# A change to a kernel

A Trainium2 kernel in raw Bass. Each change is traced through the code before it is run; then its result is given, and at the end why.

## The inputs

From the reference program:

~~~python
kernel_name = 'mk_metaformer_d2_conv_nchw128_1a2163'
~~~

The reference program's inputs, by name, type and shape:

~~~text
x: float32 [4, 128, 64, 64]
L0_conv_gamma: float32 [128]
L0_conv_beta: float32 [128]
L0_conv_W_in: float32 [512, 128]
L0_conv_conv_w: float32 [256, 1, 4]
L0_conv_conv_b: float32 [256]
L0_conv_W_x: float32 [40, 256]
L0_conv_W_dt: float32 [256, 8]
L0_conv_b_dt: float32 [256]
L0_conv_A_log: float32 [256, 16]
L0_conv_D_skip: float32 [256]
L0_conv_W_out: float32 [128, 256]
L0_conv_W_p: float32 [128, 128]
L0_conv_b_p: float32 [128]
L0_conv_s1: float32 [1]
L0_conv_s2: float32 [1]
L0_ffn_router_w: float32 [128, 8]
L0_ffn_router_b: float32 [8]
L0_ffn_expert_w: float32 [8, 128, 128]
L0_ffn_expert_b: float32 [8, 128]
L1_conv_w_d: float32 [128, 128, 9]
L1_conv_b_d: float32 [128]
L1_conv_w_u: float32 [128, 128, 9]
L1_conv_b_u: float32 [128]
L1_conv_w_r: float32 [128, 128, 9]
L1_conv_b_r: float32 [128]
L1_conv_w_l: float32 [128, 128, 9]
L1_conv_b_l: float32 [128]
L1_ffn_sigma: float32 [16]
L1_ffn_phi: float32 [4096, 16]
L1_ffn_M_u: float32 [4, 3, 128, 128]
L1_ffn_M_phi_plus: float32 [4, 16, 128, 128]
L1_ffn_M_phi_minus: float32 [4, 16, 128, 128]
L1_ffn_log_weights: float32 [4]
L1_ffn_gumbel: float32 [4]
~~~

## The kernel

This version passes the check below. Parts that the changes do not touch are left out, as marked.

~~~python
from contextlib import ExitStack
import concourse.bass as bass
from concourse import mybir
F32 = mybir.dt.float32
F32R = mybir.dt.float32r
BF16 = mybir.dt.bfloat16
U32 = mybir.dt.uint32
ALU = mybir.AluOpType
ACT = mybir.ActivationFunctionType
AX = mybir.AxisListType
C = 128
IMG = 4
LEN = 4096
TOK = IMG * LEN
SIDE = 64
NT = 512
QUAD = 4 * NT
class Scope:
# ... lines 19 to 21 left out
    def sb(self, name, shape, dt=F32):
        return self.ctx.enter_context(self.nc.sbuf_tensor(f"{self.tag}_{name}", shape, dt))
    def ps(self, name, shape, dt=F32):
        return self.ctx.enter_context(self.nc.psum_tensor(f"{self.tag}_{name}", shape, dt))
    def sem(self, name):
        self.semaphores.append(self.nc.alloc_semaphore(f"{self.tag}_{name}"))
        return self.semaphores[-1]
# ... lines 29 to 33 left out
def load_stage(nc, tag, pairs):
    with ExitStack() as ctx:
# ... lines 36 to 39 left out
        def _(sp):
            for dst, src in pairs:
                sp.dma_start(dst, src).then_inc(moved, 16)
            sp.wait_ge(moved, 16 * len(pairs))
def layernorm_stage(nc, tag, consts, src, dst, scale, bias, gamma=None):
    GROUP = 4
    BLOCK = NT // 128
    ROUNDS = TOK // (GROUP * NT)
    STEPS = ROUNDS + 2
    MEANS = 3
    SPREADS = 3
    with ExitStack() as ctx:
# ... lines 52 to 145 left out
        def _(dve):
            def centre(m):
# ... lines 148 to 150 left out
                nc.vector.tensor_tensor(dst[:, cols(m)], src[:, cols(m)], mean_bank[:, m % MEANS],
                                        ALU.subtract).then_inc(centred, 1)
# ... lines 153 to 159 left out
            def scale_tile(m):
# ... lines 161 to 165 left out
                if gamma is None:
                    nc.vector.tensor_tensor(tile, tile, spread_bank[:, m % SPREADS], ALU.mult).then_inc(normed, 1)
                else:
                    nc.vector.scalar_tensor_tensor(out=tile, in0=tile, scalar=gamma, in1=spread_bank[:, m % SPREADS],
                                                   op0=ALU.mult, op1=ALU.mult).then_inc(normed, 1)
# ... lines 171 to 181 left out
INNER = 2 * C
STATES = 16
TAPS = 4
HIST = TAPS - 1
QUADS = 4
PARTS = 4
BLOCKS_OF_32 = INNER // 32
GROUPS = QUADS * BLOCKS_OF_32
TB = NT // C
ON_DVE = (0, 1)
ON_ACT = tuple(PARTS * t + part for part in (2, 3) for t in range(TB))
ACT_STEPS = ((0,), (1, 2), (3,), (4, 5), (6,), (7,), (), ())
# ... lines 194 to 202 stand in the diff
        u = s.sb("u", [C, 2, 2, NT])
        gate = s.sb("gate", [C, 2, 2, NT])
        dt = s.sb("dt", [C, 2, NT])
        dtu = s.sb("dtu", [C, 2, NT])
        x_dbl = s.sb("x_dbl", [C, NT])
        soft_pos = s.sb("soft_pos", [C, 2, NT])
        dt_rep = s.sb("dt_rep", [C, BLOCKS_OF_32, NT])
        decay = s.sb("decay", [C, DECAYS, NT])
        dtu_t = s.sb("dtu_t", [C, TB, INNER])
        b_t = s.sb("b_t", [C, 2, TB, STATES])
# ... lines 213 to 215 left out
        c_rep = s.sb("c_rep", [C, QUADS, NT])
# ... lines 217 to 222 left out
        front = s.ps("front", [C, 2, NT])
        misc = s.ps("misc", [C, NT])
        y_bank = s.ps("y_bank", [C, 2, NT])
        inject = s.ps("inject", [C, 3, NT])
        fronted = s.sem("fronted")
        front_step = s.sem("front_step")
        hist_ready = s.sem("hist_ready")
        misc_made = s.sem("misc_made")
        misc_read = s.sem("misc_read")
        corrected = s.sem("corrected")
        dt_part = s.sem("dt_part")
        dt_ready = s.sem("dt_ready")
        dtu_ready = s.sem("dtu_ready")
        dt_stored = s.sem("dt_stored")
        dt_loaded = [s.sem(f"dt_loaded{k}") for k in range(BLOCKS_OF_32)]
        prod_dve = s.sem("prod_dve")
        prod_act = s.sem("prod_act")
        injected = s.sem("injected")
        decayed = s.sem("decayed")
        scanned = s.sem("scanned")
# ... lines 243 to 250 stand in the diff
        masked = s.sem("masked")
        zeroed = s.sem("zeroed")
# ... lines 253 to 260 stand in the diff
        def tile_cols(i, tile):
            return bass.ds(i * (2 * NT) + (PAD + tile * NT), NT)
        def loop(engine):
# ... lines 264 to 269 stand in the diff
                sp.wait_ge(dt_stored, 16 * U + 16)
# ... lines 271 to 285 stand in the diff
                pe.wait_ge(skip_ready, V + 1)
                nc.tensor.matmul(front[:, 0], w["order"][:, q % 2], xh[:, tile_cols(i, q // 2)],
                                 start=True, stop=True).then_inc(fronted, 1)
            def front_conv(V, q, half, taps):
                if taps[0] == 0:
                    pe.wait_ge(front_step, STEPS * V + 1)
                    pe.wait_ge(hist_ready, V + 1)
                for j in taps:
                    mm = nc.tensor.matmul(front[:, half], conv_in[:, j, half * C:(half + 1) * C],
                                          x_in[:, q % 2, q // 2, j:j + NT],
                                          start=(j == 0), stop=(j == TAPS - 1), skip_group_check=True)
                if taps[-1] == TAPS - 1:
                    mm.then_inc(fronted, 1)
            def front_z(V, q, half):
                if half == 0:
                    pe.wait_ge(misc_read, MISC * V + 1)
                else:
                    pe.wait_ge(front_step, STEPS * V + 2)
                nc.tensor.matmul(front[:, 0] if half else misc[:], w["in"][:, INNER + half * C:INNER + (half + 1) * C],
                                 x_in[:, q % 2, q // 2, HIST:HIST + NT], start=True, stop=True).then_inc(fronted, 1)
            def front_x(V, q):
                pe.wait_ge(front_step, STEPS * V + 3)
# ... lines 308 to 327 stand in the diff
                    pe.wait_ge(dtu_ready, V + 1)
                for t in range(TB):
                    mm = nc.tensor.transpose(misc[:, C * t:C * (t + 1)], dtu[:, half, C * t:C * (t + 1)],
                                             consts["ident"][:])
                mm.then_inc(misc_made, 1)
            def make_inject(U, n):
                j, k = n // BLOCKS_OF_32, n % BLOCKS_OF_32
                if k == 0:
                    pe.wait_ge(prod_dve, DVE_PRODS * (QUADS * U + j + 1))
                    pe.wait_ge(prod_act, ACT_PRODS * (QUADS * U + j + 1))
                pe.wait_ge(scanned, GROUPS * U + ((7, 8, 6)[n] if n < 3 else n + 6))
                for t in range(TB):
# ... lines 340 to 358 stand in the diff
            pe.wait_ge(zeroed, 1)
            pe.wait_ge(prepared, 1)
            for half in range(2):
                for k in range(PARTS):
                    nc.tensor.matmul(y_bank[32 * k:32 * (k + 1), half], w["sum_sel"][:], h[:, k], start=True, stop=True,
                                     skip_group_check=True)
            front_order(0, 0, 0)
            for half in range(2):
                front_conv(0, 0, half, range(TAPS))
            for half in range(2):
# ... lines 369 to 380 stand in the diff
            make_inject(0, 0)
            make_inject(0, 1)
            with loop(mybir.EngineType.PE) as i:
                for q in range(4):
                    U, V = 4 * i + q, 4 * i + (q + 1)
                    vq, wq = (q + 1) % 4, (q + 2) % 4
                    wi = i + (q + 2) // 4
                    for n in range(GROUPS):
                        if n < GROUPS - 2:
# ... lines 390 to 426 stand in the diff
        @block.scalar
        def _(act):
            def act_order(V, q):
                act.wait_ge(fronted, 8 * V + 1)
                act.wait_ge(hist_ready, V + 1)
                nc.scalar.activation(x_in[:, q % 2, q // 2, HIST:HIST + NT], front[:, 0], ACT.Identity,
# ... lines 433 to 441 stand in the diff
                    nc.scalar.activation((u, gate)[k // 2][:, q % 2, k % 2], src, ACT.Silu,
                                         bias=bias).then_inc(front_step, 1)
# ... lines 444 to 450 stand in the diff
                nc.scalar.activation(b_t[:, q % 2], misc[:].rearrange("p (t r) -> p t r", t=TB)[:, :, 0:STATES],
                                     ACT.Copy).then_inc(misc_read, 1)
            def act_dt(V, first=False):
                if not first:
                    act.wait_ge(dt_ready, V)
                for half in range(2):
                    act.wait_ge(fronted, 8 * V + 7 + half)
                    bias = w["b_dt"][:, half:half + 1]
                    nc.scalar.activation(soft_pos[:, half], front[:, half], ACT.Relu, bias=bias).then_inc(front_step, 1)
                    act.wait_ge(front_step, STEPS * V + 7 + 2 * half)
                    nc.scalar.activation(front[:, half], front[:, half], ACT.Abs, bias=bias).then_inc(front_step, 1)
            def act_exp(V, first=False):
                act.wait_ge(front_step, STEPS * V + 10)
                nc.scalar.activation(front[:], front[:], ACT.Exp, scale=-1.0).then_inc(front_step, 1)
                act.wait_ge(front_step, STEPS * V + 11)
                if not first:
                    act.wait_ge(misc_made, MISC * V - MISC + T_AT[1] + 1)
# ... lines 468 to 478 stand in the diff
                    act.wait_ge(prod_dve, DVE_PRODS * QUADS * V)
                    act.wait_ge(prod_act, ACT_PRODS * QUADS * V)
                nc.scalar.activation(dtu_t[:, :, half * C:(half + 1) * C],
                                     misc[:].rearrange("p (t c) -> p t c", t=TB), ACT.Copy).then_inc(misc_read, 1)
            def make_prod(V, q, j, at):
                if at == ON_ACT[0]:
                    if j == 0:
                        act.wait_ge(misc_read, MISC * V + T_AT[1] + 2)
                    act.wait_ge(injected, BLOCKS_OF_32 * (QUADS * V + j + 1))
                t, part = at // PARTS, at % PARTS
                n = PARTS * j + part
                nc.scalar.activation(prod[:, j % 2, t, :, part], dtu_by_32[:, t], ACT.Identity,
                                     scale=b_t[:, q % 2, t, n:n + 1]).then_inc(prod_act, 1)
            def make_decay(U, n):
                j, k = n // BLOCKS_OF_32, n % BLOCKS_OF_32
                if j == 0:
                    act.wait_ge(dt_loaded[k], 64 * U + 64)
                act.wait_ge(scanned, GROUPS * U + ((7, 8, 3, 4, 5, 6)[n] if n < DECAYS else n + 3))
                nc.scalar.activation(decay[:, n % DECAYS], dt_rep[:, k], ACT.Exp,
                                     scale=neg_a[:, n:n + 1]).then_inc(decayed, 1)
            nc.scalar.activation(neg_a[:], neg_a[:], ACT.Exp).then_inc(a_ready, 1)
            act.wait_ge(zeroed, 1)
            act_order(0, 0)
            act_silu(0, 0, first=True)
            act_x(0, first=True)
            act_b(0, 0)
# ... lines 505 to 515 stand in the diff
            act.wait_ge(prepared, 1)
            for n in range(LEAD):
                make_decay(0, n)
            with loop(mybir.EngineType.Activation) as i:
                for q in range(4):
                    U, V = 4 * i + q, 4 * i + (q + 1)
                    vq, wq = (q + 1) % 4, (q + 2) % 4
                    for n in range(GROUPS):
                        if n < GROUPS - LEAD:
# ... lines 525 to 557 stand in the diff
                dst = x_in[:, q % 2, q // 2, 0:HIST]
                src = x_in[:, q % 2, 1 - q // 2, NT:NT + HIST]
                if first:
                    nc.vector.memset(dst, 0.0).then_inc(hist_ready, 1)
                    return
                dve.wait_ge(front_step, STEPS * (V - 1) + 1)
                if q // 2:
                    nc.vector.tensor_copy(dst, src).then_inc(hist_ready, 1)
                else:
                    nc.vector.tensor_scalar(dst, src, w["mask"][:, bass.ds(i, 1)], None,
                                            ALU.mult).then_inc(hist_ready, 1)
            def correct(V, first=False):
                dve.wait_ge(front_step, STEPS * V + 12)
                if not first:
# ... lines 572 to 577 stand in the diff
            def make_prod(V, q, j, part):
                if part == ON_DVE[0]:
                    if j == 0:
                        dve.wait_ge(misc_read, MISC * V + T_AT[1] + 2)
                    dve.wait_ge(injected, BLOCKS_OF_32 * (QUADS * V + j + 1))
                n = PARTS * j + part
                factor = b_t[:, q % 2, :, n:n + 1].unsqueeze(3).to_broadcast([C, TB, BLOCKS_OF_32, 32])
                nc.vector.tensor_tensor(prod[:, j % 2, :, :, part], dtu_by_32, factor, ALU.mult).then_inc(prod_dve, 1)
            def scan(U, n, v):
                b, k = n // PARTS, n % PARTS
                if k == 0:
                    dve.wait_ge(summed, 8 * U + ((2, 3, 1)[b] if b < 3 else b + 1))
                if n % 2 == 0:
                    dve.wait_ge(carried, 16 * U + (n // 2 + 1))
                dve.wait_ge(decayed, GROUPS * U + (n + 1))
# ... lines 593 to 606 stand in the diff
                if v == 0:
                    out = xh[:, tile_cols(i, (q - 1) // 2)]
                else:
                    dve.wait_ge(stored, 2 * i + q // 2 + 1)
                    out = skip[:]
                nc.vector.scalar_tensor_tensor(out=out, in0=x_in[:, v, p, HIST:HIST + NT],
                                               scalar=w["s"][:, v:v + 1], in1=front[:, 0],
                                               op0=ALU.mult, op1=ALU.add).then_inc(skip_ready, 1)
            for half in range(2):
                for j in range(TAPS):
# ... lines 617 to 619 left out
            nc.vector.tensor_scalar(neg_a[:], neg_a[:], -1.0, None, ALU.mult).then_inc(prepared, 1)
            for z in (x_in, h, u, gate, carry, skip, zero):
                nc.vector.memset(z[:], 0.0)
            nc.vector.memset(xh[:, 0:PAD], 0.0)
            nc.vector.memset(xh[:, PAD + TOK:], 0.0).then_inc(zeroed, 1)
            dve.wait_ge(zeroed, 1)
            dve.sem_inc(injected, 16)
            dve.sem_inc(scanned, 8)
            dve.sem_inc(weighed, 16)
            dve.sem_inc(carried, 32)
            dve.sem_inc(summed, 2)
# ... lines 631 to 641 stand in the diff
            with loop(mybir.EngineType.DVE) as i:
                for q in range(4):
                    U, V = 4 * i + q, 4 * i + (q + 1)
                    vq, wq = (q + 1) % 4, (q + 2) % 4
                    wi = i + (q + 2) // 4
                    if q < 2:
                        dve.wait_ge(carried, 16 * U + 16)
                        nc.vector.tensor_scalar(carry[:, q % 2], carry[:, q % 2], w["mask"][:, bass.ds(i, 1)],
                                                None, ALU.mult).then_inc(masked, 1)
                        dve.wait_ge(masked, 2 * i + q + 1)
                    for n in range(GROUPS):
                        scan(U, n, q % 2)
                        if n % 8 in (0, 3):
                            if n < 24:
                                make_prod(U, q, n // 8 + 1, ON_DVE[n % 8 // 3])
# ... lines 657 to 681 stand in the diff
                nc.gpsimd.tensor_tensor(carry[:, v, 2 * n:2 * n + 2], h[:, at:at + 2, NT - 1],
                                        zero[:].to_broadcast([C, 2]), ALU.add).then_inc(carried, 1)
# ... lines 684 to 717 stand in the diff
        s = Scope(nc, ctx, tag)
        bank = s.ps("bank", [C, 4, NT])
        bias = s.sb("bias", [C, 1])
# ... lines 721 to 726 left out
        def _(pe):
            nc.tensor.matmul(bank[:, 0, 0:1], w["w_p"][:], w["beta"][:], start=True, stop=True).then_inc(beta_ready, 1)
# ... lines 729 to 735 left out
        def _(dve):
            dve.sem_inc(added, 4)
            dve.wait_ge(beta_ready, 1)
            nc.vector.tensor_tensor(bias[:], bank[:, 0, 0:1], w["b_p"][:], ALU.add).then_inc(bias_ready, 1)
            dve.wait_ge(bias_ready, 1)
            with dve.Fori(0, TOK // QUAD) as i:
                for t in range(4):
                    dve.wait_ge(projected, 4 * i + t + 1)
                    tile = x[:, bass.ds(i * QUAD + t * NT, NT)]
                    nc.vector.scalar_tensor_tensor(out=tile, in0=bank[:, t], scalar=bias[:, 0:1], in1=tile,
                                                   op0=ALU.add, op1=ALU.add).then_inc(added, 1)
EXPERTS = 8
SUB = NT // 128
RING = 4
def experts_stage(nc, tag, consts, w, xn, x):
    with ExitStack() as ctx:
# ... lines 752 to 766 left out
        gated = s.sb("gated", [C, RING, NT])
# ... lines 768 to 789 left out
        def _(pe):
# ... lines 791 to 810 left out
            def expert(j, slot, e):
                pe.wait_ge(gated_ready, EXPERTS * j + e + RING + 1)
                nc.tensor.matmul(out_bank[:, slot], w["expert"][:, e], gated[:, e % RING],
                                 start=False, stop=(e == EXPERTS - 1), skip_group_check=True).then_inc(mixed, 1)
# ... lines 815 to 819 left out
            pe.sem_inc(mixed, RING)
            pe.sem_inc(turned, 1)
# ... lines 822 to 840 left out
        def _(act):
            def copy(i, slot):
                nc.scalar.activation(x_tile[:, slot], xn[:, bass.ds(i * 2 * NT + slot * NT, NT)],
                                     ACT.Copy).then_inc(copied, 1)
# ... lines 845 to 847 left out
            def gate_rows(j, slot):
                act.wait_ge(turned, j + 2)
                nc.scalar.activation(gates_t[:, slot], turn_bank[:], ACT.Copy).then_inc(gates_ready, 1)
# ... lines 851 to 861 left out
        def _(dve):
            def router(j, part, first=False):
                done = ROUTER * j
                lanes = [C, SUB, EXPERTS]
                if part == 0:
                    dve.wait_ge(routed, j + 1)
                    nc.vector.tensor_tensor(logits[:].rearrange("p k e -> p (k e)"), logit_bank[:, 0:SUB * EXPERTS],
                                            w["router_b"][:].rearrange("p k e -> p (k e)"), ALU.add).then_inc(step, 1)
                if part == 1:
# ... lines 871 to 873 left out
                    nc.vector.tensor_tensor(gap[:], best[:, :, 1], best[:, :, 0], ALU.subtract).then_inc(step, 1)
                    for k in range(SUB):
                        nc.vector.max_index(out=best_at[:, k], in_max=best[:, k], in_values=logits[:, k]).then_inc(step, 1)
                if part == 2:
# ... lines 878 to 880 left out
                    nc.vector.tensor_scalar(denom[:], ratio[:], 1.0, None, ALU.add).then_inc(step, 1)
                    dve.wait_ge(step, done + 12)
                    nc.vector.reciprocal(share[:, :, 0], denom[:]).then_inc(step, 1)
                    for r in range(2):
                        nc.vector.tensor_tensor(hot[:, r], w["index"][:].unsqueeze(1).to_broadcast(lanes),
                                                at[:, :, r:r + 1].to_broadcast(lanes), ALU.is_equal).then_inc(step, 1)
                    dve.wait_ge(step, done + 13)
                    nc.vector.tensor_tensor(share[:, :, 1], ratio[:], share[:, :, 0], ALU.mult).then_inc(step, 1)
                if part == 3:
                    dve.wait_ge(step, done + 16)
                    for r in range(2):
                        nc.vector.tensor_tensor(hot[:, r], hot[:, r], share[:, :, r:r + 1].to_broadcast(lanes),
                                                ALU.mult).then_inc(step, 1)
# ... lines 894 to 907 left out
            def gate(i, j, slot, e):
# ... lines 909 to 913 left out
            def add(i, j, slot):
# ... lines 915 to 918 left out
            part = [bias_part[:, p] for p in range(3)]
# ... lines 920 to 952 left out
def sweep_stage(nc, tag, w, a):
    with ExitStack() as ctx:
        s = Scope(nc, ctx, tag)
        run = s.sb("run", [C, 2, IMG, SIDE + 2 * EDGE])
        part = s.sb("part", [C, 2, IMG // 2 * SIDE])
# ... lines 958 to 976 left out
        def each_step(eng, k, do):
            d = PASSES[k][1]
            first = 1 if d > 0 else SIDE - 2
# ... lines 980 to 1037 left out
FILTERS = 16
# ... lines 1039 to 1234 left out
def forward_stage(nc, tag, w, turned_dram, uhat_dram):
    FREE = 32 * C
    with ExitStack() as ctx:
# ... lines 1238 to 1247 left out
        src = turned_dram.rearrange("(b p n) c -> p b (n c)", b=IMG, p=128)
# ... lines 1249 to 1350 left out
def spectral_stage(nc, tag, w, m_stack, phi_dram, uhat_dram, y_dram, yhat_dram):
    HALF = 64
# ... lines 1353 to 1355 left out
    PARTS = 2 * IMG
    with ExitStack() as ctx:
# ... lines 1358 to 1368 left out
        y_bank = s.ps("y_bank", [C, 2, 4, C])
# ... lines 1370 to 1391 left out
        def _(sp):
            def load_phi(i, n, h, first=False):
                if not first:
                    sp.wait_ge(built, BUILDS * (n - 1))
                src = phi_dram[bass.ds(i, 1)].rearrange("o q (r f) -> (o q) r f", r=2)[:, :, HALF * h:HALF * (h + 1)]
# ... lines 1397 to 1452 left out
        def _(pe):
            def apply(n, half, c):
# ... lines 1455 to 1460 left out
                for part in range(2):
                    for tile in range(4):
                        f = GROUPS * tile + c
                        first = (1 - part) * IMG
# ... lines 1465 to 1515 left out
        def _(act):
            def copy_y(n, j):
# ... lines 1518 to 1520 left out
                nc.scalar.activation(y[:, j // 2, 4 * (j % 2):4 * (j % 2) + 4], y_bank[:, j % 2],
                                     ACT.Copy).then_inc(y_copied, 1)
# ... lines 1523 to 1533 left out
        def _(dve):
            def copy_x(n, h):
# ... lines 1536 to 1538 left out
                nc.vector.tensor_scalar(x[:, h, :, 0:IMG], x_bank[:, :, 1].rearrange("c b f -> c f b"), -1.0, None,
                                        ALU.mult).then_inc(x_ready, 1)
# ... lines 1541 to 1549 left out
            for sem, credit in ((g_act, 1), (g_dve, 1), (applied, 16), (y_copied, 2), (y_moved[0], 64),
                                (y_moved[1], 64), (x_ready, 1), (z_made, 2), (z_copied, 1), (z_stored, 16)):
                dve.sem_inc(sem, credit)
# ... lines 1553 to 1563 left out
def inverse_stage(nc, tag, w, yhat_dram, x_dram, out_dram):
    X = 2
    CH = 8
    CHUNKS = C // X // CH
    OUT = X * BLOCKS
    with ExitStack() as ctx:
# ... lines 1570 to 1584 left out
        def _(sp):
            def load(c):
                if c >= 2:
                    sp.wait_ge(transformed, N * (c - 1))
                src = yhat_dram[2:].rearrange("p (x e) n -> (p x) e n", x=X)[:, CH * c:CH * (c + 1)]
                sp.dma_start(rows[:, c % 2], src).then_inc(rows_loaded[c % 2], 16)
# ... lines 1591 to 1617 left out
        def _(dve):
            for c in range(CHUNKS):
                dve.wait_ge(x_loaded[c % 2], 16 * X * (c // 2 + 1))
                for k in range(N):
                    dve.wait_ge(transformed, N * c + k + 1)
                    tile = x[:, c % 2, k]
                    nc.vector.scalar_tensor_tensor(out=tile, in0=bank[0:OUT, k].rearrange("p (b t) -> p b t", b=IMG),
                                                   scalar=w["mask_col"][:, 0:1], in1=tile, op0=ALU.mult,
                                                   op1=ALU.add).then_inc(added, 1)
def metaformer(nc, a, out):
    Scope.semaphores = []
    with ExitStack() as ctx:
        def scratch(name, shape, dt=F32):
            return nc.dram_tensor(name, shape, dt).ap()
        turned_dram = scratch("turned", [TOK, C])
        x_dram = scratch("x_kept", [C, TOK])
        uhat_dram = scratch("uhat", [PLANES, IMG, 128, C])
# ... lines 1635 to 1640 stand in the diff
        small = {n: ctx.enter_context(nc.sbuf_tensor(f"sb_{n}", shape, F32)) for n, shape in (
            ("weight", [C, 4]), ("segment", [C, 4]), ("sigma4", [C, 1]), ("mask_col", [64, 1]))}
        with ExitStack() as held:
            consts = buffers(held, ["ident", "mean"])
            load_stage(nc, "load_consts", [(consts[n][:], a[n]) for n in consts])
            wide = held.enter_context(nc.sbuf_tensor("wide", [C, PAD + TOK + PAD], F32))
            xh = wide[:, PAD:PAD + TOK]
# ... lines 1648 to 1661 stand in the diff
                load_stage(nc, "load_proj", [(x[:], a["x"])] + [(w[n][:], a[n]) for n in w])
                layernorm_stage(nc, "norm_m1", consts, xh, xh, 1.0, 1e-5, gamma=w["gamma"][:, 0:1])
                project_stage(nc, "project", w, xh, x)
                layernorm_stage(nc, "norm_t0", consts, x, xh, 1.0, 1e-5)
                with ExitStack() as moe:
# ... lines 1667 to 1669 left out
                    experts_stage(nc, "experts", consts, w, wide[:, PAD:], x)
# ... lines 1671 to 1706 left out
def kernel(**inputs):
# ... lines 1708 to 1712 left out
    i = {k: np.asarray(v) for k, v in inputs.items()}
    m = {k[len("L0_conv_"):]: v for k, v in i.items() if k.startswith("L0_conv_")}
    h = INNER // 2
    def over_partitions(v, rows=C):
        return np.ascontiguousarray(np.broadcast_to(v[None], (rows, *v.shape)))
    def by_half(v):
        return np.ascontiguousarray(v.reshape(2, h, *v.shape[1:]).swapaxes(0, 1))
    order = np.zeros((C, 2, C), np.float32)
    for c in range(C):
# ... lines 1722 to 1730 stand in the diff
        for e in range(EXPERTS):
            pick[EXPERTS * part + e, e] = 1
        expert_bias[EXPERTS * part:EXPERTS * (part + 1)] = i["L0_ffn_expert_b"]
    mask = np.ones((C, PAIRS + 1), np.float32)
    mask[:, ::PAIRS // IMG] = 0
# ... lines 1736 to 1738 left out
    planes = np.array([[plane(p, j) for p in range(PLANES)] for j in range(BLOCKS)])
# ... lines 1740 to 1758 left out
    x_dbl = np.zeros((C, INNER), np.float32)
    rank = m["W_dt"].shape[1]
    x_dbl[:2 * STATES] = m["W_x"][rank:]
    x_dbl[2 * STATES:2 * STATES + rank] = m["W_x"][:rank]
    dt_proj = np.zeros((C, INNER), np.float32)
    dt_proj[2 * STATES:2 * STATES + rank] = m["W_dt"].T
    a_log = m["A_log"].reshape(INNER // 32, 32, QUADS, PARTS).transpose(3, 1, 2, 0).reshape(C, GROUPS)
    directions = "durl"
    m_phi = np.stack([i["L1_ffn_M_phi_plus"], i["L1_ffn_M_phi_minus"]], 1)
# ... lines 1768 to 1778 stand in the diff
        "router": i["L0_ffn_router_w"], "expert": i["L0_ffn_expert_w"].transpose(1, 0, 2),
        "bias": expert_bias, "ident_b": np.eye(C, dtype=ml_dtypes.bfloat16), "pick": pick,
        "router_b": over_partitions(np.broadcast_to(i["L0_ffn_router_b"], (SUB, EXPERTS))),
        "index": over_partitions(np.arange(EXPERTS, dtype=np.float32)),
        "sweep": np.stack([i["L1_conv_w_" + d] for d in directions]).transpose(2, 0, 3, 1),
        "sweep_b": np.stack([i["L1_conv_b_" + d] for d in directions], 1),
        "log_weights": over_partitions(i["L1_ffn_log_weights"]), "gumbel": over_partitions(i["L1_ffn_gumbel"]),
        "sigma": np.tile(i["L1_ffn_sigma"], C // FILTERS)[:, None], "segment_of": segment_of,
# ... lines 1787 to 1800 left out
~~~

## The check

Each version is built for the chip and then run in the instruction-level simulator with its race detector on. The run must end, and the outputs must be finite and agree with the reference within bounds. A version can fail by a data race, a semaphore race, a deadlock, NaN or inf, wrong values, a read of memory that it has not written, or a refusal by the build. The simulator fills memory that was never written with NaN and refuses most reads of bytes that still belong to an earlier tile. The race detector takes semaphore waits and drains, with what follows from them, as order. Queue order serves between TensorE's matmuls and transposes, except in the row-tile case below; on another engine it does not order a compute instruction's write after an earlier compute instruction's read, whatever the distance. It also counts as data races, when nothing orders them, two engines on one PSUM bank and 32-partition quadrant, reads included; two matmuls from different row tiles of one tiling mode into one bank and quadrant; and two Pool instructions in which different Q7 cores both read or both write the same 16 partitions, the cores being counted from each operand's start partition. A wait on an engine's compute instruction covers its earlier compute instructions. Most reads of SBUF or PSUM bytes last written under another tensor's name are refused, padding included.

## Change 1, to the kernel above

~~~diff
--- before.py
+++ after.py
@@ -194,9 +194,9 @@
 DECAYS = 6
 LEAD = 4
 PAIRS = TOK // (2 * NT)
-COLUMNS = (("gamma", 0, 1), ("beta", 1, 1), ("conv_b", 2, 2), ("b_dt", 4, 2), ("d", 6, 2), ("s", 8, 2))
+COLUMNS = (("gamma", 0, 1), ("beta", 1, 1), ("conv_b", 2, 2), ("b_dt", 4, 2), ("s", 6, 2))
 PAD = NT
-def mamba_stage(nc, tag, consts, w, xh, dt_dram):
+def mamba_stage(nc, tag, consts, w, xh, dt_dram, c_dram):
     with ExitStack() as ctx:
         s = Scope(nc, ctx, tag)
         x_in = s.sb("x_in", [C, 2, 2, HIST + NT])
@@ -243,8 +243,11 @@
         carried = s.sem("carried")
         weighed = s.sem("weighed")
         summed = s.sem("summed")
-        y_ready = s.sem("y_ready")
         gated = s.sem("gated")
+        c_stored = s.sem("c_stored")
+        c_loaded = [s.sem(f"c_loaded{j}") for j in range(QUADS)]
+        less = s.sem("less")
+        skipped = s.sem("skipped")
         out_ready = s.sem("out_ready")
         skip_ready = s.sem("skip_ready")
         stored = s.sem("stored")
@@ -253,8 +256,8 @@
         prepared = s.sem("prepared")
         a_ready = s.sem("a_ready")
         block = ctx.enter_context(nc.Block())
-        BT, C_AT, T_AT = 0, (1, 2, 5, 6), (3, 4)
-        MISC = 7
+        BT, T_AT = 0, (1, 2)
+        MISC = 3
         STEPS = 13
         DVE_PRODS = len(ON_DVE)
         ACT_PRODS = len(ON_ACT)
@@ -264,6 +267,19 @@
             return nc.Fori(0, PAIRS, engines=(engine,), hint_back_edge=True)
         @block.sync
         def _(sp):
+            def spread_c(V, quads, first=False):
+                if 0 in quads:
+                    sp.wait_ge(front_step, STEPS * V + 6)
+                    for j in range(QUADS):
+                        if not first:
+                            sp.wait_ge(c_loaded[j], 16 * V)
+                    sp.dma_start(c_dram, x_dbl[STATES:2 * STATES]).then_inc(c_stored, 16)
+                    sp.wait_ge(c_stored, 16 * V + 16)
+                for j in quads:
+                    if not first:
+                        sp.wait_ge(weighed, 16 * V + (4 * j + 4))
+                    src = c_dram[PARTS * j:PARTS * (j + 1)].unsqueeze(1).to_broadcast([PARTS, 32, NT])
+                    sp.dma_start(c_rep[:, j].rearrange("(p d) t -> p d t", d=32), src).then_inc(c_loaded[j], 16)
             def spread_dt(U, first=False):
                 sp.wait_ge(dt_ready, U + 1)
                 sp.dma_start(dt_dram.rearrange("(h c) t -> c h t", h=2), dt[:]).then_inc(dt_stored, 16)
@@ -271,15 +287,20 @@
                 for k in range(BLOCKS_OF_32):
                     if not first:
                         sp.wait_ge(decayed, GROUPS * U - BLOCKS_OF_32 + k + 1)
-                    for part in range(PARTS):
-                        sp.dma_start(dt_rep[32 * part:32 * (part + 1), k],
-                                     dt_dram[32 * k:32 * (k + 1)]).then_inc(dt_loaded[k], 16)
+                    src = dt_dram[32 * k:32 * (k + 1)].unsqueeze(0).to_broadcast([PARTS, 32, NT])
+                    sp.dma_start(dt_rep[:, k].rearrange("(p d) t -> p d t", d=32), src).then_inc(dt_loaded[k], 16)
+            spread_c(0, range(QUADS), first=True)
             spread_dt(0, first=True)
             with loop(mybir.EngineType.SP) as i:
                 for q in range(4):
-                    spread_dt(4 * i + (q + 1))
+                    V = 4 * i + (q + 1)
+                    spread_c(V, (0, 1))
+                    spread_dt(V)
+                    spread_c(V, (2, 3))
             for k in range(BLOCKS_OF_32):
-                sp.wait_ge(dt_loaded[k], 64 * (4 * PAIRS + 1))
+                sp.wait_ge(dt_loaded[k], 16 * (4 * PAIRS + 1))
+            for j in range(QUADS):
+                sp.wait_ge(c_loaded[j], 16 * (4 * PAIRS + 1))
         @block.tensor
         def _(pe):
             def front_order(i, V, q):
@@ -308,20 +329,16 @@
                 nc.tensor.matmul(front[:, 1], w["x"][:, 0], u[:, q % 2, 0], start=True, stop=False)
                 nc.tensor.matmul(front[:, 1], w["x"][:, 1], u[:, q % 2, 1], start=False,
                                  stop=True).then_inc(fronted, 1)
-            def front_dt(V):
+            def front_dt(V, half):
                 pe.wait_ge(front_step, STEPS * V + 6)
-                for half in range(2):
-                    nc.tensor.matmul(front[:, half], w["dt"][:, half * C:(half + 1) * C], x_dbl[:],
-                                     start=True, stop=True).then_inc(fronted, 1)
+                nc.tensor.matmul(front[:, half], w["dt"][:, half * C:(half + 1) * C], x_dbl[:],
+                                 start=True, stop=True).then_inc(fronted, 1)
             def turn_b(V):
                 pe.wait_ge(front_step, STEPS * V + 6)
                 for t in range(TB):
                     mm = nc.tensor.transpose(misc[:, C * t:C * (t + 1)], x_dbl[:, C * t:C * (t + 1)],
                                              consts["ident"][:])
                 mm.then_inc(misc_made, 1)
-            def spread_c(V, j):
-                pe.wait_ge(misc_read, MISC * V + C_AT[j] + 1)
-                nc.tensor.matmul(misc[:], w["spread_c"][:, j], x_dbl[:], start=True, stop=True).then_inc(misc_made, 1)
             def turn_dtu(V, half):
                 pe.wait_ge(misc_read, MISC * V + T_AT[half] + 1)
                 if half == 0:
@@ -340,19 +357,23 @@
                     mm = nc.tensor.transpose(inject[:, n % 3, C * t:C * (t + 1)],
                                              prod[:, j % 2, t, k].rearrange("p n c -> p (n c)"), consts["ident"][:])
                 mm.then_inc(injected, 1)
+            def skip_u(U, q, half):
+                if half == 0:
+                    pe.wait_ge(gated, U + 1)
+                nc.tensor.matmul(y_bank[:, half], w["d"][:, half], u[:, q % 2, half], start=True, stop=False,
+                                 skip_group_check=True).then_inc(skipped, 1)
             def add_up(U, b):
                 j, half = b // 2, b % 2
                 pe.wait_ge(weighed, 16 * U + (16 + 2 * b + 2))
-                if j == 0:
-                    pe.wait_ge(y_ready, U + 2)
                 for k in range(PARTS):
                     mm = nc.tensor.matmul(y_bank[32 * k:32 * (k + 1), half], w["sum_sel"][:],
-                                          h[:, PARTS * (b % 3) + k], start=(j == 0), stop=(j == QUADS - 1),
+                                          h[:, PARTS * (b % 3) + k], start=False, stop=(j == QUADS - 1),
                                           skip_group_check=True)
                 mm.then_inc(summed, 1)
             def out_proj(U, V):
                 pe.wait_ge(gated, U + 1)
                 pe.wait_ge(corrected, V + 1)
+                pe.wait_ge(dt_ready, V + 1)
                 nc.tensor.matmul(front[:, 0], w["out"][:, 0], y[:, 0], start=True, stop=False)
                 nc.tensor.matmul(front[:, 0], w["out"][:, 1], y[:, 1], start=False,
                                  stop=True).then_inc(out_ready, 1)
@@ -369,12 +390,10 @@
                 front_z(0, 0, half)
             front_x(0, 0)
             turn_b(0)
-            front_dt(0)
-            spread_c(0, 0)
-            spread_c(0, 1)
+            for half in range(2):
+                front_dt(0, half)
             for half in range(2):
                 turn_dtu(0, half)
-            spread_c(0, 2)
             front_order(0, 1, 1)
             for half in range(2):
                 front_conv(1, 1, half, range(TAPS))
@@ -390,37 +409,31 @@
                             make_inject(U, n + 2)
                         else:
                             make_inject(V, n + 2 - GROUPS)
-                        if n == 1:
-                            spread_c(U, 3)
                         if n == 3:
                             add_up(4 * i + (q - 1), 7)
-                        if n == 5:
+                        if n == 4:
                             front_z(V, vq, 0)
-                        if n == 8:
+                        if n in (5, 6):
+                            skip_u(U, q, n - 5)
+                        if n == 7:
                             front_z(V, vq, 1)
                         if n == 9:
                             front_x(V, vq)
-                        if n == 10:
+                        if n == 11:
                             turn_b(V)
-                            front_dt(V)
+                        if n in (11, 12):
+                            front_dt(V, n - 11)
                         if n % 4 == 3 and n >= 7:
                             add_up(U, n // 4 - 1)
                         if n == 17:
                             out_proj(U, V)
-                        if n == 15:
-                            spread_c(V, 0)
-                        if n == 19:
-                            spread_c(V, 1)
                         if n in (21, 22):
                             turn_dtu(V, n - 21)
-                        if n == 24:
+                        if n == 22:
                             front_order(wi, 4 * i + (q + 2), wq)
-                        if n in (25, 26):
-                            front_conv(4 * i + (q + 2), wq, 0, range(2 * (n - 25), 2 * (n - 25) + 2))
-                        if n == 26:
-                            spread_c(V, 2)
-                        if n in (28, 29):
-                            front_conv(4 * i + (q + 2), wq, 1, range(2 * (n - 28), 2 * (n - 28) + 2))
+                        if n >= 24:
+                            half, tap = (n - 24) // TAPS, n % TAPS
+                            front_conv(4 * i + (q + 2), wq, half, (tap,))
             U = 4 * PAIRS
             add_up(U - 1, 7)
             out_proj(U, U)
@@ -433,9 +446,10 @@
                                      bias=w["beta"][:, 0:1], scale=w["gamma"][:, 0:1]).then_inc(front_step, 1)
             def act_silu(V, q, first=False):
                 if not first:
-                    act.wait_ge(y_ready, V + 1)
-                    act.wait_ge(gated, V)
+                    act.wait_ge(skipped, 2 * V - 1)
                 for k in range(4):
+                    if k == 2 and not first:
+                        act.wait_ge(gated, V)
                     act.wait_ge(fronted, 8 * V + 2 + k)
                     bias = w["conv_b"][:, k:k + 1] if k < 2 else 0.0
                     src = (front[:, 0], front[:, 1], misc[:], front[:, 0])[k]
@@ -444,7 +458,7 @@
             def act_x(V, first=False):
                 act.wait_ge(fronted, 8 * V + 6)
                 if not first:
-                    act.wait_ge(misc_made, MISC * V)
+                    act.wait_ge(c_stored, 16 * V)
                 nc.scalar.activation(x_dbl[:], front[:, 1], ACT.Copy).then_inc(front_step, 1)
             def act_b(V, q):
                 act.wait_ge(misc_made, MISC * V + BT + 1)
@@ -468,11 +482,7 @@
                 nc.scalar.activation(dtu[:], front[:], ACT.Identity, bias=1.0).then_inc(front_step, 1)
             def act_ln(V):
                 act.wait_ge(corrected, V + 1)
-                nc.scalar.activation(dtu[:], dtu[:], ACT.Ln).then_inc(front_step, 1)
-            def copy_c(V, j):
-                act.wait_ge(misc_made, MISC * V + C_AT[j] + 1)
-                act.wait_ge(weighed, 16 * V + (4 * j + 4))
-                nc.scalar.activation(c_rep[:, j], misc[:], ACT.Copy).then_inc(misc_read, 1)
+                nc.scalar.activation(front[:], dtu[:], ACT.Ln).then_inc(front_step, 1)
             def copy_dtu(V, half, first=False):
                 act.wait_ge(misc_made, MISC * V + T_AT[half] + 1)
                 if half == 0 and not first:
@@ -505,11 +515,8 @@
             act_dt(0, first=True)
             act_exp(0, first=True)
             act_ln(0)
-            copy_c(0, 0)
-            copy_c(0, 1)
             for half in range(2):
                 copy_dtu(0, half, first=True)
-            copy_c(0, 2)
             act_order(1, 1)
             for at in ON_ACT:
                 make_prod(0, 0, 0, at)
@@ -525,33 +532,27 @@
                             make_decay(U, n + LEAD)
                         else:
                             make_decay(V, n + LEAD - GROUPS)
+                        if n in (23, 24):
+                            copy_dtu(V, n - 23)
                         for a in ACT_STEPS[n % 8]:
                             if n < 24:
                                 make_prod(U, q, n // 8 + 1, ON_ACT[a])
                             else:
                                 make_prod(V, vq, 0, ON_ACT[a])
-                        if n == 4:
-                            copy_c(U, 3)
-                        if n == 7:
+                        if n == 8:
                             act_silu(V, vq)
-                        if n == 10:
+                        if n == 11:
                             act_x(V)
-                        if n == 12:
+                        if n == 13:
                             act_b(V, vq)
+                        if n == 14:
                             act_dt(V)
-                        if n == 13:
+                        if n == 15:
                             act_exp(V)
-                        if n == 16:
+                        if n == 18:
                             act_ln(V)
-                            copy_c(V, 0)
-                        if n == 20:
-                            copy_c(V, 1)
-                        if n in (22, 23):
-                            copy_dtu(V, n - 22)
-                        if n == 25:
+                        if n == 23:
                             act_order(4 * i + (q + 2), wq)
-                        if n == 28:
-                            copy_c(V, 2)
         @block.vector
         def _(dve):
             def history(i, V, q, first=False):
@@ -572,6 +573,10 @@
                     dve.wait_ge(dt_stored, 16 * V)
                 nc.vector.scalar_tensor_tensor(out=dt[:], in0=dtu[:], scalar=-1.0, in1=front[:], op0=ALU.add,
                                                op1=ALU.subtract).then_inc(corrected, 1)
+            def make_dt(V):
+                dve.wait_ge(less, V + 1)
+                dve.wait_ge(front_step, STEPS * V + 13)
+                nc.vector.tensor_tensor(dt[:], dt[:], front[:], ALU.add).then_inc(dt_ready, 1)
             def make_dtu(V, q):
                 dve.wait_ge(dt_ready, V + 1)
                 nc.vector.tensor_tensor(dtu[:], dt[:], u[:, q % 2], ALU.mult).then_inc(dtu_ready, 1)
@@ -593,14 +598,12 @@
                 dve.wait_ge(injected, GROUPS * U + (16 + n + 1))
                 nc.vector.tensor_tensor_scan(h[:, PARTS * (b % 3) + k], decay[:, n % DECAYS], inject[:, n % 3],
                                              carry[:, v, n:n + 1], ALU.mult, ALU.add).then_inc(scanned, 1)
-            def end_y(U, q):
+            def end_gate(U, q):
                 dve.wait_ge(summed, 8 * U + 3)
                 dve.wait_ge(out_ready, U + 2)
                 for half in range(2):
-                    e = nc.vector.scalar_tensor_tensor(out=y[:, half], in0=u[:, (q - 1) % 2, half],
-                                                       scalar=w["d"][:, half:half + 1], in1=y_bank[:, half],
-                                                       op0=ALU.mult, op1=ALU.add)
-                e.then_inc(y_ready, 1)
+                    e = nc.vector.tensor_tensor(y[:, half], gate[:, (q - 1) % 2, half], y_bank[:, half], ALU.mult)
+                e.then_inc(gated, 1)
             def end_skip(i, U, q):
                 v, p = (q - 1) % 2, ((q - 1) // 2) % 2
                 dve.wait_ge(out_ready, U + 3)
@@ -631,11 +634,12 @@
             dve.sem_inc(misc_read, 1)
             dve.sem_inc(skip_ready, 2)
             dve.sem_inc(out_ready, 2)
-            dve.sem_inc(y_ready, 1)
+            dve.sem_inc(skipped, 1)
             dve.sem_inc(stored, 1)
             history(0, 0, 0, first=True)
             history(0, 1, 1, first=True)
             correct(0, first=True)
+            make_dt(0)
             make_dtu(0, 0)
             for part in ON_DVE:
                 make_prod(0, 0, 0, part)
@@ -657,25 +661,25 @@
                             else:
                                 make_prod(V, vq, 0, ON_DVE[n % 8 // 3])
                         if n == 5:
-                            end_y(U, q)
-                        if n == 15:
+                            end_gate(U, q)
+                        if n == 16:
                             correct(V)
+                        if n == 18:
+                            make_dt(V)
                         if n == 20:
+                            make_dtu(V, vq)
+                        if n == 21:
                             end_skip(i, U, q)
-                        if n == 19:
-                            make_dtu(V, vq)
                         if n == 23:
                             history(wi, 4 * i + (q + 2), wq)
             U = 4 * PAIRS
-            end_y(U, 0)
+            end_gate(U, 0)
             end_skip(PAIRS, U, 0)
         @block.gpsimd
         def _(pool):
-            def steps_dt(V):
-                pool.wait_ge(front_step, STEPS * V + 13)
-                nc.gpsimd.tensor_tensor(soft_pos[:], soft_pos[:], dtu[:], ALU.add).then_inc(dt_part, 1)
-                pool.wait_ge(dt_part, V + 1)
-                nc.gpsimd.tensor_tensor(dt[:], soft_pos[:], dt[:], ALU.subtract).then_inc(dt_ready, 1)
+            def subtract(V):
+                pool.wait_ge(corrected, V + 1)
+                nc.gpsimd.tensor_tensor(dt[:], soft_pos[:], dt[:], ALU.subtract).then_inc(less, 1)
             def keep(U, n, v):
                 pool.wait_ge(scanned, GROUPS * U + (2 * n + 10))
                 at = PARTS * (n // 2 % 3) + 2 * (n % 2)
@@ -684,34 +688,29 @@
             def weigh(U, n):
                 j = n // 4
                 at = PARTS * (n // 2 % 3) + 2 * (n % 2)
-                pool.wait_ge(misc_read, MISC * U + C_AT[j] + 2)
+                if n % 4 == 0:
+                    pool.wait_ge(c_loaded[j], 16 * U + 16)
                 pool.wait_ge(carried, 16 * U + (32 + n + 1))
                 nc.gpsimd.tensor_tensor(h[:, at:at + 2], h[:, at:at + 2],
                                         c_rep[:, j].unsqueeze(1).to_broadcast([C, 2, NT]),
                                         ALU.mult).then_inc(weighed, 1)
-            def end_gate(U, q):
-                pool.wait_ge(y_ready, U + 2)
-                nc.gpsimd.tensor_tensor(y[:], y[:], gate[:, (q - 1) % 2], ALU.mult).then_inc(gated, 1)
             def store(i, U, q):
                 pool.wait_ge(skip_ready, U + 3)
                 tile = xh[:, tile_cols(i, q // 2 - 1)]
                 nc.gpsimd.tensor_tensor(tile, tile, skip[:], ALU.add).then_inc(stored, 1)
             pool.wait_ge(zeroed, 1)
-            steps_dt(0)
+            subtract(0)
             with loop(mybir.EngineType.Pool) as i:
                 for q in range(4):
                     U, V = 4 * i + q, 4 * i + (q + 1)
                     for n in range(16):
                         keep(U, n, q % 2)
                         weigh(U, n)
-                        if n == 2:
-                            end_gate(U, q)
-                        if n == 8:
-                            steps_dt(V)
+                        if n == 7:
+                            subtract(V)
                         if n == 10 and q % 2 == 0:
                             store(i, U, q)
             U = 4 * PAIRS
-            end_gate(U, 0)
             store(PAIRS, U, 0)
 def project_stage(nc, tag, w, src, x):
     with ExitStack() as ctx:
@@ -1635,6 +1634,7 @@
         yhat_dram = scratch("yhat", [2 + PLANES, C, NT])
         y_dram = scratch("y_within", [1 + FREQS, 128, 2 * IMG, C])
         dt_dram = scratch("dt_kept", [INNER, NT])
+        c_dram = scratch("c_kept", [STATES, NT])
         phi_dram = scratch("phi_hat", [FREQS, 3 * QS, 2 * 128])
         def buffers(stack, names, tag="sb"):
             return {n: stack.enter_context(nc.sbuf_tensor(f"{tag}_{n}", list(a[n].shape), a[n].dtype)) for n in names}
@@ -1648,14 +1648,15 @@
             load_stage(nc, "load_x", [(xh, a["x"])])
             layernorm_stage(nc, "norm_0", consts, xh, xh, 1 + 1e-5, 1e-6 * 1e-5)
             with ExitStack() as inner:
-                names = ["order", "in", "x_proj", "dt_proj", "out_proj", "sum_sel", "spread_c", "mask", "columns",
+                names = ["order", "in", "x_proj", "dt_proj", "out_proj", "sum_sel", "skip_d", "mask", "columns",
                          "a_log", "conv_w"]
                 w = buffers(inner, names)
                 load_stage(nc, "load_mamba", [(w[n][:], a[n]) for n in names])
                 w["x"], w["dt"], w["out"] = w["x_proj"], w["dt_proj"], w["out_proj"]
+                w["d"] = w["skip_d"]
                 for n, first, count in COLUMNS:
                     w[n] = w["columns"][:, first:first + count]
-                mamba_stage(nc, "mamba", consts, w, wide, dt_dram)
+                mamba_stage(nc, "mamba", consts, w, wide, dt_dram, c_dram)
             with ExitStack() as inner:
                 x = inner.enter_context(nc.sbuf_tensor("x_sb", [C, TOK], F32))
                 w = buffers(inner, ["gamma", "beta", "w_p", "b_p"], tag="proj")
@@ -1722,9 +1723,9 @@
         order[c, 0, c] = 1
         order[(c % 8) * 16 + c // 8, 1, c] = 1
     sum_sel = np.tile(np.eye(32, dtype=np.float32), (PARTS, 1))
-    spread_c = np.zeros((C, QUADS, PARTS, 32), np.float32)
-    for n in range(STATES):
-        spread_c[STATES + n, n // PARTS, n % PARTS] = 1
+    skip_d = np.zeros((C, 2, C), np.float32)
+    for c in range(INNER):
+        skip_d[c % C, c // C, c % C] = m["D_skip"][c]
     pick = np.zeros((C, EXPERTS, C), ml_dtypes.bfloat16)
     expert_bias = np.zeros((C, C), np.float32)
     for part in range(3):
@@ -1768,11 +1769,11 @@
     arrays = {
         "x": i["x"].reshape(IMG, C, LEN).transpose(1, 0, 2).reshape(C, TOK),
         "ident": np.eye(C, dtype=np.float32), "mean": np.full((C, C), 1 / C, np.float32),
-        "order": order, "sum_sel": sum_sel, "spread_c": spread_c.reshape(C, QUADS, C), "mask": mask,
+        "order": order, "sum_sel": sum_sel, "skip_d": skip_d, "mask": mask,
         "in": m["W_in"].T, "x_proj": by_half(x_dbl.T), "dt_proj": dt_proj, "out_proj": by_half(m["W_out"].T),
         "gamma": m["gamma"][:, None], "beta": m["beta"][:, None],
         "columns": np.concatenate([
-            m["gamma"][:, None], m["beta"][:, None], by_half(m["conv_b"]), by_half(m["b_dt"]), by_half(m["D_skip"]),
+            m["gamma"][:, None], m["beta"][:, None], by_half(m["conv_b"]), by_half(m["b_dt"]),
             over_partitions(np.concatenate([m["s1"], m["s2"]]))], 1),
         "a_log": a_log, "conv_w": over_partitions(m["conv_w"][:, 0].T),
         "w_p": m["W_p"].T, "b_p": m["b_p"][:, None],
~~~

### Trace

1. The hunks in order.
- `COLUMNS`: `d` is removed and `s` moves to column 6. `mamba_stage` gains `c_dram`.
- Semaphores: `y_ready` is removed. `c_stored`, `c_loaded[0..3]`, `less` and `skipped` are added. `MISC` goes from 7 to 3 and `T_AT` becomes (1, 2).
- SP: `spread_c` is new. `spread_dt` issues one DMA per `k` instead of four, and the tail waits are rescaled to 16.
- PE: `front_dt` is split by half, `spread_c` is removed, and `skip_u` opens the `y_bank` groups. `add_up` uses `start=False`, `out_proj` also waits for `dt_ready`, and the loop slots move.
- ACT: `act_silu`, `act_x` and `act_ln` change, `copy_c` is removed, and slots move.
- DVE: `make_dt` is new, and `end_y` becomes `end_gate`.
- Pool: `subtract` replaces `steps_dt`, `end_gate` leaves, and `weigh` waits on `c_loaded`.
- Host: `skip_d` replaces `spread_c`, and `columns` loses `D_skip`.

2. Columns. `s` now starts at column 6. The host concatenation gives gamma 1, beta 1, conv_b 2, b_dt 2, then s1 and s2 at 6 and 7. That matches `("s", 6, 2)`. `skip_d` is [C, 2, C] against `spread_c` at [C, 4, C], so SBUF use shrinks here.

3. Does the new `MISC` arithmetic hold? Each tile makes three uses counted by `misc_made`: `turn_b` and two `turn_dtu`. `misc_read` likewise counts `act_b` and two `copy_dtu`, with a credit of 1. `front_z(V, 0)` waits for 3V+1, which means all three reads of tile V-1. `turn_dtu(V, 0)` waits for 3V+2, the `act_b` of V. `make_prod` waits for 3V+4, both copies. In `act_exp` the wait is 3V-3+2+1 = 3V, the last transpose of V-1. The counts agree.

4. `y_bank`: does `skip_u` with `start=True` destroy a partial sum? PE order in trip U is `add_up(U-1, 7)` at n=3, `skip_u` at n=5 and 6, and `add_up(U, 0)` at n=7. `pe.wait_ge(gated, U + 1)` makes it follow `end_gate(U)`, which reads the finished sum after `summed` reaches 8U+3. That value is the credit of 2, plus `add_up(-1, 7)`, plus 8U. The two halves are separate 2 KiB banks. As the Trainium skill's PSUM page states, a first matmul clears the bits of its bank over the quadrants it writes and then sets them on the columns it writes, so the later `start=False` writes add to the skip term. Before the loop, the `y_bank` matmuls on zeroed `h` set every quadrant.

5. `u` and `gate` reuse. `act_silu(V)` overwrites the buffer of V-2. `skipped` carries a credit of 1 and gains 2 per tile, so 2V-1 is met after both halves of `skip_u(V-2)`. PE had already waited on `dtu_ready` for that tile, which covers DVE's read in `make_dtu`. For `gate`, `gated >= V` means `end_gate(V-1)`, the reader of tile V-2's gate. Both are ordered.

6. `front` as destination of `act_ln`. It waits on `corrected`, so DVE has finished reading `front`. `make_dt` waits for `less` at V+1 and `front_step` at 13V+13, then adds. The next PE writer, `out_proj`, waits for `dt_ready` at V+1. The arithmetic is soft_pos minus dt plus ln, as before. PE at n=17 has already issued inject 19, so DVE can pass `scan(18)` to `make_dt`. Nothing there forms a cycle.

7. `spread_c` counters. The store to `c_dram` waits for `front_step` 13V+6 and for every earlier `c_loaded`. The load of quad j waits for `weighed` 16V+4j+4, which with the credit of 16 is `weigh(V-1, 4j+3)`. `weigh(U, 4j)` waits for `c_loaded[j]` 16U+16, one DMA per tile. `act_x` waits for `c_stored` 16V before rewriting `x_dbl`. These agree.

8. `spread_dt`, the other DMA whose count changed. Before, the inner `for part in range(PARTS)` issued four DMAs of +16 on `dt_loaded[k]`, so each tile added 64. Now there is one:
`sp.dma_start(dt_rep[:, k].rearrange("(p d) t -> p d t", d=32), src).then_inc(dt_loaded[k], 16)`.
Each tile therefore adds 16. The tail wait was rescaled to `16 * (4 * PAIRS + 1)`. Who else waits on this semaphore? `make_decay` on ACT:
`if j == 0: act.wait_ge(dt_loaded[k], 64 * U + 64)`.
That function lies between the hunk starting at old line 468, which ends inside `copy_dtu`, and the one starting at old line 505. It is therefore unchanged, and the printed kernel text stands with 64.

9. First trip by hand. The ACT prologue runs `for n in range(LEAD): make_decay(0, n)`. With n=0, j=0 and k=0 it waits for `dt_loaded[0] >= 64`. SP runs `spread_dt(0, first=True)`, after which `dt_loaded[0]` = 16.

Could a credit supply the other 48? DVE's `sem_inc` lines, printed from `injected` through `stored`, name `injected`, `scanned`, `weighed`, `carried`, `summed`, `misc_read`, `skip_ready`, `out_ready`, `skipped` and `stored`. `dt_loaded` is not among them.

Could SP run ahead to reach 64? It would need `spread_dt(1)`, `(2)` and `(3)`. Already `spread_c(1, (0, 1))` waits for `front_step` 13+6 = 19, which needs ACT's `act_x(1)` inside the loop, behind the blocked `make_decay(0, 0)`. `spread_dt(1)` also waits for `decayed >= 32 - 8 + 1` = 25, while `decayed` is 0.

ACT waits for SP, and SP waits for ACT. DVE's `scan(0, 0)` waits for `decayed` 1, and Pool and PE wait for scans. All engines stop.

10. The new SBUF-side pattern `(p d) t -> p d t` needs a look too. The Trainium skill's DMA page warns that a non-leading dim stepping whole partitions is mis-addressed, because the partition comes from dim 0 only. Here dim 0 steps 32 rows and dim 1 steps one. The two dims collapse into a plain 128-partition walk, and whether the lowering merges them is not shown. If it does not, `c_rep` and `dt_rep` would be filled at wrong addresses. Yet their first consumers, `make_decay` for `dt_rep` and `weigh` for `c_rep`, both sit behind the stopped point, since `weigh` needs `carried` and thus scans. A refusal at build or a stray-write report stays a lesser possibility.

11. Weighing. The counters for `misc`, `y_bank`, `u`, `gate`, `front` and `c_rep` close. The wait for 64 on a semaphore that receives 16 per tile cannot be met on any schedule, and it is reached in the prologue before any scan. The partition-split destination is uncertain and ranks below it. The forecast is that the run never ends: a deadlock at `make_decay(0, 0)`.

Verdict before the run: it deadlocks (chance of passing: 3 in 100).

### Result

The version was refused by the build.

~~~text
AssertionError: Cannot rearrange SBTensorHandle or PSumTensorHandle across different partitions
  line 1659, in metaformer: mamba_stage(nc, "mamba", consts, w, wide, dt_dram, c_dram)
  line 268, in mamba_stage: @block.sync
  line 292, in _: spread_c(0, range(QUADS), first=True)
  line 282, in spread_c: sp.dma_start(c_rep[:, j].rearrange("(p d) t -> p d t", d=32), src).then_inc(c_loaded[j], 16)
~~~

## Trying a fix

Step 10 named the pattern and left a build refusal as the lesser possibility; line 282 raises it on `c_rep[:, j].rearrange("(p d) t -> p d t", d=32)`. The same slip stands in `spread_dt`. Four DMAs on 32-partition slices cure both, and 64 per tile also meets step 9's wait.

~~~diff
--- before.py
+++ after.py
@@ -273,5 +273,5 @@
                     for j in range(QUADS):
                         if not first:
-                            sp.wait_ge(c_loaded[j], 16 * V)
+                            sp.wait_ge(c_loaded[j], 64 * V)
                     sp.dma_start(c_dram, x_dbl[STATES:2 * STATES]).then_inc(c_stored, 16)
                     sp.wait_ge(c_stored, 16 * V + 16)
@@ -279,6 +279,8 @@
                     if not first:
                         sp.wait_ge(weighed, 16 * V + (4 * j + 4))
-                    src = c_dram[PARTS * j:PARTS * (j + 1)].unsqueeze(1).to_broadcast([PARTS, 32, NT])
-                    sp.dma_start(c_rep[:, j].rearrange("(p d) t -> p d t", d=32), src).then_inc(c_loaded[j], 16)
+                    for part in range(PARTS):
+                        row = PARTS * j + part
+                        sp.dma_start(c_rep[32 * part:32 * (part + 1), j],
+                                     c_dram[row:row + 1].to_broadcast([32, NT])).then_inc(c_loaded[j], 16)
             def spread_dt(U, first=False):
                 sp.wait_ge(dt_ready, U + 1)
@@ -288,6 +290,7 @@
                     if not first:
                         sp.wait_ge(decayed, GROUPS * U - BLOCKS_OF_32 + k + 1)
-                    src = dt_dram[32 * k:32 * (k + 1)].unsqueeze(0).to_broadcast([PARTS, 32, NT])
-                    sp.dma_start(dt_rep[:, k].rearrange("(p d) t -> p d t", d=32), src).then_inc(dt_loaded[k], 16)
+                    for part in range(PARTS):
+                        sp.dma_start(dt_rep[32 * part:32 * (part + 1), k],
+                                     dt_dram[32 * k:32 * (k + 1)]).then_inc(dt_loaded[k], 16)
             spread_c(0, range(QUADS), first=True)
             spread_dt(0, first=True)
@@ -299,7 +302,7 @@
                     spread_c(V, (2, 3))
             for k in range(BLOCKS_OF_32):
-                sp.wait_ge(dt_loaded[k], 16 * (4 * PAIRS + 1))
+                sp.wait_ge(dt_loaded[k], 64 * (4 * PAIRS + 1))
             for j in range(QUADS):
-                sp.wait_ge(c_loaded[j], 16 * (4 * PAIRS + 1))
+                sp.wait_ge(c_loaded[j], 64 * (4 * PAIRS + 1))
         @block.tensor
         def _(pe):
@@ -690,5 +693,5 @@
                 at = PARTS * (n // 2 % 3) + 2 * (n % 2)
                 if n % 4 == 0:
-                    pool.wait_ge(c_loaded[j], 16 * U + 16)
+                    pool.wait_ge(c_loaded[j], 64 * U + 64)
                 pool.wait_ge(carried, 16 * U + (32 + n + 1))
                 nc.gpsimd.tensor_tensor(h[:, at:at + 2], h[:, at:at + 2],
~~~

Each destination is now a plain slice of 32 partitions, the form that the passing version built. Both load semaphores gain 64 per tile, and every printed wait on them counts 64, `make_decay` included. State `4 * j + part` still fills its 32 rows. The new risks are the one-row DRAM broadcast and faults the build refusal hid in the moved slots or in the reuse of `front` and `y_bank`; their counters close when recounted, so a pass is likely. Chance of passing: 80 in 100.

The patched version passed the check.

The run confirms that the patched version builds and passes; it was not run on a chip. The patch cures the fault, since no SBUF destination splits its partition dim now. It gives up one part of the change, the single DMA per block or quad: `dt_rep` is again filled by four, and `c_rep` also takes four. The 16-against-64 deadlock was never run alone, so the run does not prove it.

## Why change 1 failed

The deciding rule comes from the message: a rearrange of an `SBTensorHandle` or `PSumTensorHandle`, as this raw Bass kernel's tensors are, may not split its partition dim. The Trainium skill's DMA page names the hazard of such an operand in a DMA: the DGE takes the partition from dim 0 only, and a later dim that steps whole partitions mis-addresses. Before the change, `dt_rep` was filled through plain slices of 32 partitions and `c_rep` by a ScalarE copy, so no operand split that dim.

A second fault lay behind the refusal. A wait has to count what its semaphore receives per tile, and the changed `spread_dt` no longer supplied what the unchanged `make_decay` awaits. The four DMAs restore that supply, so `make_decay` stays as printed.

On a chip. The build refuses this version, so no program exists and nothing reaches a chip.

The trace in hindsight. Step 10 reached the deciding line and weighed it wrongly. It said that the two dims "collapse into a plain 128-partition walk", left open whether the lowering merges them, and kept a build refusal as "a lesser possibility". It ranked the operand by when its consumers run. A refused operand is met while the program is built, before any semaphore value exists, so it comes ahead of every deadlock in the run.

The replaced code showed the hint: four DMAs filled `dt_rep[32 * part:32 * (part + 1), k]`, none splitting the partition dim of an SBUF operand.

Steps 8 and 9 hold on the printed code, though the refusal kept their deadlock from being run; the patched version restores the count of 64 on the supply side. Step 11 inherits the wrong ranking. Step 7 closed the `c_rep` counters without testing the destination operand.

To carry over. When a change adds a rearrange of an SBUF or PSUM tensor, check whether it splits the partition dim, and rank a refusal of that operand ahead of any deadlock in the run. When a change alters how many DMAs feed a semaphore, recount every wait on it, in unchanged functions too.
